# A change to a kernel

A Trainium2 kernel in Tile for eight cores. Each change is traced through the code before it is run; then its result is given, and at the end why.

## The inputs

From the reference program:

~~~python
kernel_name = 'mk_macaron_d1_jaxref_r8_1ec511'
~~~

The reference program's inputs, by name, type and shape, before any split over the cores:

~~~text
L0_attn_x: bfloat16 [2, 512, 512]
L0_attn_norm_w: bfloat16 [512]
L0_attn_in_proj_w: bfloat16 [18560, 512]
L0_attn_conv_w: bfloat16 [10240, 4]
L0_attn_conv_b: bfloat16 [10240]
L0_attn_dt_bias: bfloat16 [128]
L0_attn_A_log: bfloat16 [128]
L0_attn_Dp: bfloat16 [128]
L0_attn_gnorm_w: bfloat16 [8192]
L0_attn_out_proj_w: bfloat16 [512, 8192]
L0_ffn_A: bfloat16 [8, 16, 512]
L0_ffn_B: bfloat16 [8, 512, 16]
L0_ffn_Wr: bfloat16 [8, 512]
L0_ffn_br: bfloat16 [8]
~~~

## The kernel

This version passes the check below. Parts that the changes do not touch are left out, as marked.

~~~python
import ml_dtypes
import numpy as np
from concourse import bass, mybir
BF = mybir.dt.bfloat16
F16 = mybir.dt.float16
F32 = mybir.dt.float32
ACT = mybir.ActivationFunctionType
ALU = mybir.AluOpType
AX = mybir.AxisListType
GROUPS = [list(range(8))]
EPS = 1e-5
NEG = -30000.0
A_FLOOR = -75.0
NRAW = 6
NREP = 5
def input_shard_spec():
    m = ("core_a", "core_b", "hbm")
    return {
        "L0_attn_x": (None, m, None),
        "L0_attn_dt_bias": (m,),
        "L0_attn_A_log": (m,),
        "L0_attn_Dp": (m,),
        "L0_attn_gnorm_w": (m,),
        "L0_attn_out_proj_w": (None, m),
    }
def _tables():
    t = {}
    t["ident"] = np.eye(128).astype(ml_dtypes.bfloat16)
    t["idr"] = np.repeat(np.eye(32), 4, axis=0).astype(ml_dtypes.bfloat16)
    t["ident16"] = np.eye(128).astype(np.float16)
    k = np.arange(128)
    t["tri"] = (k[:, None] <= k[None, :]).astype(np.float32)
    t["mask"] = (k[None, :] >= k[:, None]).astype(ml_dtypes.bfloat16)
    mv = np.zeros((128, 16, 128), np.float16)
    for p in range(2):
        for h in range(16):
            mv[p * 16 + h, h, :] = 1
    half = np.arange(64)
    mv[64:, :, :] = np.where((k // 2)[None, :] < half[:, None], NEG, 0.0).astype(np.float16)[:, None, :]
    t["mv"] = mv.reshape(128, 2048)
    st = np.zeros((128, 128), np.float16)
    st[32:64] = 1
    st[64:] = ((k // 2)[None, :] == half[:, None]).astype(np.float16)
    t["st"] = st
    sel = np.zeros((128, 4, 64), np.float32)
    for e in range(4):
        sel[k, e, e * 16 + k % 16] = 1
    rsel = np.zeros((128, 128), np.float32)
    pick = np.zeros((128, 64), np.float32)
    for tok in range(64):
        row = tok // 16 * 32 + tok % 16
        rsel[64 + tok, row] = 1
        pick[row, tok] = 1
    t["pick"] = pick
    t["pad"] = np.concatenate([rsel, pick, -pick], axis=1).astype(ml_dtypes.bfloat16)
    t["sel"] = sel.reshape(128, 256).astype(ml_dtypes.bfloat16)
    return t
def kernel(tc, ins, outs):
# ... lines 59 to 62 left out
    out = outs[0]
    tabs = {n: nc.inline_tensor(v, name=f"tab_{n}") for n, v in _tables().items()}
    with (
        tc.sbuf_pool(name="const", bufs=1) as cp,
        tc.tile_pool(name="dram", bufs=1, space=bass.MemoryType.DRAM) as dp,
        tc.psum_pool(name="psum", bufs=2) as pp,
    ):
        def ps_mm():
            return pp.tile([128, 512], F32, tag="mm", name="mm")
        def ps_tp(dt=BF, shape=(128, 1024)):
            return pp.tile(list(shape), dt, tag="tp", name="tp")
        def ps_q():
            return pp.tile([128, 512], F32, tag="q", name="q", bufs=4)
        early = tc.sbuf_pool(name="early", bufs=1)
        ep = early.__enter__()
        x0 = cp.tile([128, 512], BF, name="x0")
        nc.sync.dma_start(out=x0[:], in_=x_in[:, :, :].rearrange("b t d -> (b t) d"))
        an = ep.tile([128, 512], BF, name="an")
        nc.sync.dma_start(out=an[:], in_=ins["L0_ffn_A"][:, :, :].rearrange("h r d -> (h r) d"))
        bnat = ep.tile([128, 4, 8, 16], BF, name="bnat")
        for q in range(4):
            nc.sync.dma_start(
                out=bnat[:, q],
                in_=ins["L0_ffn_B"][:, q * 128 : (q + 1) * 128, :].rearrange("h p r -> p h r"),
            )
        pid = nc.sync.partition_id()
        ident = cp.tile([128, 128], BF, name="ident")
        nc.scalar.dma_start(out=ident[:], in_=tabs["ident"][:, :])
        wrn = ep.tile([8, 512], BF, name="wrn")
        nc.scalar.dma_start(out=wrn[:], in_=ins["L0_ffn_Wr"][:, :])
        nc.scalar.preload_act_table_set("natural_log_exp_and_others")
        br_b = cp.tile([128, 8], BF, name="br_b")
        nc.gpsimd.dma_start(out=br_b[:], in_=ins["L0_ffn_br"][:].partition_broadcast(128))
        nwb = ep.tile([128, 512], BF, name="nwb")
        nc.gpsimd.dma_start(out=nwb[:], in_=ins["L0_attn_norm_w"][:].partition_broadcast(128))
        dtb = cp.tile([128, 16], F32, name="dtb")
        nc.gpsimd.dma_start(out=dtb[:], in_=ins["L0_attn_dt_bias"][:].partition_broadcast(128))
        alog = cp.tile([128, 16], F32, name="alog")
        nc.gpsimd.dma_start(out=alog[:], in_=ins["L0_attn_A_log"][:].partition_broadcast(128))
        wdn = ep.tile([16, 512], BF, name="wdn")
        nc.sync.dma_start(out=wdn[:], in_=w_in[bass.ds(pid * 16 + 18432, 16), :])
        wn = []
        wn78 = cp.tile([128, 4, 2, 512], BF, tag="big", name="wn78")
        def load_w(pr):
            t = wn78[:, pr - 7] if pr > 6 else ep.tile([128, 2, 512], BF, name=f"wn{pr}")
            wn.append(t)
            if pr == 0:
                nc.sync.dma_start(out=t[:, 0], in_=w_in[bass.ds(pid * 128 + 16384, 128), :])
                return nc.sync.dma_start(out=t[:, 1], in_=w_in[bass.ds(pid * 128 + 17408, 128), :])
            base = 8192 + (pr - 1) * 256 if pr < 5 else (pr - 5) * 256
            return nc.sync.dma_start(
                out=t if pr > 6 else t[:], in_=w_in[bass.ds(pid * 1024 + base, 256), :].rearrange("(j p) d -> p j d", p=128)
            )
        for pr in range(7):
            load_w(pr)
            if pr == 4:
                tri = cp.tile([128, 128], F32, name="tri")
                nc.sync.dma_start(out=tri[:], in_=tabs["tri"][:, :])
        eps = cp.tile([128, 1], F32, name="eps")
        nc.vector.memset(eps[:], EPS)
        eps2 = cp.tile([128, 1], F32, name="eps2")
        nc.vector.memset(eps2[:], EPS * EPS)
        one = cp.tile([128, 1], F32, name="one")
        nc.vector.memset(one[:], 1.0)
        onebf = cp.tile([128, 1], BF, name="onebf")
        nc.vector.memset(onebf[:], 1.0)
        ones = cp.tile([128, 128], F32, name="ones")
        nc.gpsimd.memset(ones[:], 1.0)
        onesb = cp.tile([128, 128], BF, name="onesb")
        nc.gpsimd.memset(onesb[:], 1.0)
        zeros = cp.tile([128, 128], BF, name="zeros")
        nc.gpsimd.memset(zeros[:], 0.0)
        E = mybir.EngineType
        sched = tc.manual_schedule(engines={E.PE, E.Activation, E.DVE, E.SP})
        sched.__enter__()
        def small(shape, name, dt=F32):
            return cp.tile(shape, dt, tag=f"sm_{name}", name=name, bufs=1)
        awt = cp.tile([128, 4, 136], BF, name="awt")
        bf8 = cp.tile([128, 512], BF, name="bf8")
# ... lines 142 to 193 left out
        wT = cp.tile([128, 4, 2320], BF, tag="wT", name="wT")
        def w_dt():
            tp = pp.tile([128, 1024], BF, tag="q", name="wtp", bufs=4)
            for k in range(4):
                nc.tensor.transpose(tp[:, k * 16 : (k + 1) * 16], wdn[:, k * 128 : (k + 1) * 128], ident[0:16, 0:16])
            nc.scalar.copy(wT[:, :, 2304:2320], tp[:, 0:64].rearrange("p (k c) -> p k c", k=4))
        def w_pair(pr, act, later=False):
            tp = pp.tile([128, 1024], BF, tag="q", name="wtp", bufs=4)
            tv = tp[:].rearrange("p (k c) -> p k c", k=4)
            for jj in range(2):
                for k in range(4):
                    nc.tensor.transpose(
                        tv[:, k, jj * 128 : (jj + 1) * 128], wn[pr][:, jj, k * 128 : (k + 1) * 128], ident[:]
                    )
            def evac():
                (nc.scalar.copy if act else nc.vector.tensor_copy)(wT[:, :, pr * 256 : (pr + 1) * 256], tv)
            return evac if later else evac()
        woT = cp.tile([128, 8, 512], BF, name="woT")
        def w_out_pair(kk):
            tp = pp.tile([128, 1024], BF, tag="q", name="wtp", bufs=4)
# ... lines 214 to 226 left out
        def ln_stats(parts, r, key=""):
            s6 = small([128, 2, 6], "s6" + key)[:, 0 : len(parts)]
            mv2 = small([128, 2], "mv2" + key)
            for i, part in enumerate(parts):
                nc.vector.bn_stats(s6[r, i], part)
            nc.vector.bn_aggr(mv2[r], s6[r])
            return mv2
        def rsqrt(src, r, name, **kw):
            ln = small([128, 1], "l" + name)
            rt = small([128, 1], name)
            nc.scalar.activation(ln[r], src, ACT.Ln, **kw)
            nc.scalar.activation(rt[r], ln[r], ACT.Exp, scale=-0.5)
            return rt
# ... lines 240 to 255 left out
        tp = pp.tile([128, 1024], BF, tag="mm", name="mm")
# ... lines 257 to 268 left out
        po = ps_mm()
        nc.tensor.matmul(po[:], ident[:], x0[:], start=True, stop=False)
        w_dt()
        tp = ps_tp()
        nc.tensor.transpose(tp[:, 0:128], low[:], ident[:])
        lt = small([128, 128], "lt", BF)
        nc.vector.tensor_copy(lt[:], tp[:, 0:128])
        nc.tensor.matmul(po[:], lt[:], bf8[:], start=False, stop=True)
        w0 = w_pair(0, True, later=True)
        mv2 = ln_stats([po[:]], full)
        h = ep.tile([128, 512], BF, name="h")
        s = rsqrt(mv2[:, 1:2], full, "s", scale=1.0 + EPS, bias=eps2[:])
        diag = ep.tile([128, 128], BF, name="diag")
        nc.scalar.activation(diag[:], ident[:], ACT.Copy, scale=s[:])
        for i in range(2):
            sl = slice(i * 256, (i + 1) * 256)
            nc.vector.scalar_tensor_tensor(
                out=h[:, sl], in0=po[:, sl], scalar=mv2[:, 0:1], in1=nwb[:, sl], op0=ALU.subtract, op1=ALU.mult
            )
        w1 = w_pair(1, True, later=True)
        hmine = cp.tile([128, 2, 4, 64], BF, name="hmine")
        for i in range(2):
            tp = ps_tp(F32, (128, 512))
            for k in range(2):
                kk = 2 * i + k
                nc.tensor.matmul(
                    tp[:, k * 128 : (k + 1) * 128], h[:, kk * 128 : (kk + 1) * 128], diag[:], start=True, stop=True
                )
            trigger = (nc.scalar.copy if i else nc.vector.tensor_copy)(
                hmine[:, :, 2 * i : 2 * i + 2, :].rearrange("p b k t -> p k b t"),
                tp[:, 0:256].rearrange("p (k b t) -> p k b t", k=2, b=2),
# ... lines 300 to 303 left out
        w_pair(3, False)
        rstd = rsqrt(mv2[:, 1:2], full, "rstd", bias=eps[:])
        rp = small([128, 1], "rp")
        nc.vector.tensor_scalar(out=rp[:], in0=rstd[:], scalar1=1.0, scalar2=None, op0=ALU.add)
        rm = small([128, 1], "rm")
        nc.vector.tensor_scalar(
            out=rm[:], in0=rstd[:], scalar1=mv2[:, 0:1], scalar2=-1.0, op0=ALU.mult, op1=ALU.mult
        )
        res = cp.tile([128, 512], F32, name="res")
        nc.vector.tensor_scalar(
            out=res[:], in0=po[:], scalar1=rp[:], scalar2=rm[:], op0=ALU.mult, op1=ALU.add
        )
        w_pair(4, True)
        w_pair(5, False)
        trigger = trigger.ins
        def after_gather(dma):
            tc.add_manual_dep(
                dma.ins,
                trigger.name,
                mybir.DependencyInfo(mybir.DependencyClass.Sync, mybir.DependencyReason.DATA),
                reason="the gather goes first on the DMA engines",
            )
        def gtab(shape, dt, name, src, rows=slice(0, 128), pool=None):
            t = (pool or cp).tile(shape, dt, name=name)
            after_gather(nc.sync.dma_start(out=t[rows], in_=src))
            return t
        sttab = gtab([128, 128], F16, "sttab", tabs["st"][:, :])
        mktab = gtab([128, 128], F16, "mktab", tabs["mv"][64:128, 0:128], slice(64, 128))
        mvboth = cp.tile([128, 2, 16, 128], F16, tag="mv", name="mvboth")
        mvs = [mvboth[:, i] for i in range(2)]
        for t in mvs:
            after_gather(nc.sync.dma_start(out=t[0:32], in_=tabs["mv"][0:32, :].rearrange("p (h i) -> p h i", h=16)))
        mvtab = gtab(
            [64, 16, 128], F16, "mvtab", tabs["mv"][0:32, :].rearrange("p (h i) -> p h i", h=16), slice(32, 64)
        )
        ident16 = gtab([128, 128], F16, "ident16", tabs["ident16"][:, :])
        st = cp.tile([128, 8, 128], F16, name="st")
        for pr in range(7, 9):
            after_gather(load_w(pr))
        hT = cp.tile([128, 2, 8, 4, 64], BF, tag="hT", name="hT")
        with tc.collective(replica_groups=GROUPS, shared_outs=[hT[:]], sems=8) as cc:
            for b in range(2):
                inc = cc.remote_dma_broadcast_einops(
                    hT[:, b], hmine[:, b], remote_sem=cc.sems[b], repeat="R p k t -> S p R k t"
                )
            for b in range(2):
                cc.wait_inc(cc.sems[b], inc, acquire=[hT[:, b]])
        res_hi = cp.tile([128, 512], BF, name="res_hi")
        nc.gpsimd.tensor_copy(res_hi[64:128], res[64:128])
        res_lo = cp.tile([128, 512], BF, name="res_lo")
        nc.gpsimd.tensor_tensor(out=res_lo[64:128], in0=res[64:128], in1=res_hi[64:128], op=ALU.subtract)
        nega = cp.tile([128, 16], F32, name="nega")
        nc.scalar.activation(nega[:], alog[:], ACT.Exp)
        raws = []
        for i in range(NRAW):
            t = cp.tile([128, 515], BF, name=f"raw{i}")
            nc.gpsimd.memset(t[:, 0:3], 0.0)
            raws.append(t)
        nc.gpsimd.tensor_copy(st[:], sttab[:].unsqueeze(1).to_broadcast([128, 8, 128]))
        for t in mvs:
            nc.gpsimd.tensor_copy(t[64:128], mktab[64:128].unsqueeze(1).to_broadcast([64, 16, 128]))
        def dt_chain():
            pd = ps_mm()
            for q in range(8):
                b, c = divmod(q, 4)
                for hh in range(2):
                    for k in range(4):
                        nc.tensor.matmul(
                            pd[hh * 64 : (hh + 1) * 64, q * 16 : (q + 1) * 16],
                            hT[:, b, 2 * c + hh, k, :],
                            wT[:, k, 2304:2320],
                            start=k == 0,
                            stop=k == 3,
                        )
            pdv = pd[:, 0:128].rearrange("p (q h) -> p q h", q=8)
            z = dtile("dz")
            nc.vector.tensor_tensor(out=z[:], in0=pdv, in1=dtb[:].unsqueeze(1).to_broadcast([128, 8, 16]), op=ALU.add)
            az = dtile("daz")
            nc.scalar.activation(az[:], z[:], ACT.Abs)
            nc.scalar.activation(az[:], az[:], ACT.Exp, scale=-1.0)
            nc.scalar.activation(az[:], az[:], ACT.Ln, bias=one[:])
            yield
            dtv = dtile("dtv")
            nc.vector.scalar_tensor_tensor(out=dtv[:], in0=z[:], scalar=0.0, in1=az[:], op0=ALU.max, op1=ALU.add)
            av = dtile("av")
            nc.vector.tensor_tensor(
                out=av[:], in0=dtv[:], in1=nega[:].unsqueeze(1).to_broadcast([128, 8, 16]), op=ALU.mult
            )
            nc.vector.tensor_scalar(out=av[:], in0=av[:], scalar1=-1.0, scalar2=A_FLOOR, op0=ALU.mult, op1=ALU.max)
            lndt = dtile("lndt")
            nc.vector.tensor_scalar(out=lndt[:], in0=dtv[:], scalar1=1e-18, scalar2=None, op0=ALU.max)
            nc.scalar.activation(lndt[:], lndt[:], ACT.Ln)
            yield
            pc = ps_tp(F32, (128, 512))
            avf = av[:].rearrange("p q h -> p (q h)")
            nc.tensor.matmul(pc[:, 0:128], tri[:], avf, start=True, stop=True)
            nc.tensor.matmul(pc[:, 128:256], ones[:], avf, start=True, stop=True)
            pcv = pc[:, 0:256].rearrange("p (s q h) -> p s q h", s=2, q=8)
            yield
            acs = dtile("acs")
            nc.vector.tensor_copy(acs[:], pcv[:, 0])
            jp = dtile("jp")
            nc.vector.tensor_tensor(out=jp[:], in0=lndt[:], in1=acs[:], op=ALU.subtract)
            pk = wp.tile([128, 8, 64], F16, name="pk")
            nc.vector.tensor_copy(pk[:, :, 0:16], jp[:])
            nc.vector.tensor_tensor(out=pk[:, :, 16:32], in0=jp[:], in1=pk[:, :, 0:16], op=ALU.subtract)
            nc.vector.tensor_copy(pk[:, :, 32:48], acs[:])
            nc.vector.tensor_tensor(out=pk[:, :, 48:64], in0=acs[:], in1=pk[:, :, 32:48], op=ALU.subtract)
            ei = dtile("ei", BF)
            nc.scalar.activation(ei[:], acs[:], ACT.Exp)
            nc.scalar.activation(dA[:], pcv[:, 1], ACT.Exp)
            nc.vector.tensor_tensor(out=dec[:], in0=jp[:], in1=pcv[:, 1], op=ALU.add)
            yield
            tpe = ps_tp()
            for q in range(8):
                nc.tensor.transpose(tpe[0:16, q * 128 : (q + 1) * 128], ei[:, q, :], ident[:])
            tpk = [pp.tile([128, 1024], F16, tag="q", name="tpk", bufs=4) for _ in range(2)]
            for q in range(8):
                nc.tensor.transpose(tpk[q // 4][0:64, (q % 4) * 128 : (q % 4 + 1) * 128], pk[:, q, :], ident16[:])
            for i in range(2):
                sl = slice(i * 4, i * 4 + 4)
                nc.scalar.copy(ipT[32:64, sl], tpk[i][32:64, 0:512].rearrange("p (q j) -> p q j", q=4))
                i, sl = 1 - i, slice(4 - i * 4, 8 - i * 4)
                nc.vector.tensor_copy(st[0:32, sl], tpk[i][0:32, 0:512].rearrange("p (q j) -> p q j", q=4))
            nc.scalar.activation(dec[:], dec[:], ACT.Exp)
            eT = wp.tile([128, 16, 128], BF, tag="E", name="eT", bufs=3)[0:16, 0:8]
            nc.scalar.copy(eT[:], tpe[0:16, :].rearrange("p (q j) -> p q j", q=8))
            nc.sync.dma_start(out=e_d[:, :, :].rearrange("q h i -> h q i"), in_=eT[:])
        def rhs_h(k, b):
            return hT[:, b, :, k, :]
        def in_proj(j, b, ps):
            for k in range(4):
                nc.tensor.matmul(
                    ps[:].rearrange("p (r t) -> p r t", r=8),
                    wT[:, k, j * 128 : (j + 1) * 128],
                    rhs_h(k, b),
                    start=k == 0,
                    stop=k == 3,
                )
            return ps
        raw_d = {}
        count = [0]
        def pre_conv(j, b, act=False):
            ps = in_proj(j, b, ps_mm())
            raw = raws[count[0] % NRAW]
            count[0] += 1
            (nc.scalar.copy if act else nc.vector.tensor_copy)(raw[:, 3:515], ps[:])
            d = dp.tile([32, 4, 515], BF, name=f"raw_d{j}_{b}")
            nc.sync.dma_start(out=d[:, :, :].rearrange("c g t -> g c t"), in_=raw[:])
            raw_d[j, b] = d
        reps = {}
        def load_rep(j, b):
            d = raw_d[j, b][:, :, :]
            t = wp.tile([128, 2060], BF, tag="rep", name="rep", bufs=NREP)
            nc.sync.dma_start(
                out=t[:, 0:2057], in_=bass.AP(d.tensor, d.offset, [[2060, 32], [1, 4], [1, 2057]])
            )
            reps[j, b] = t
        def conv(j, b, dst):
            ps = ps_mm()
            t = reps[j, b]
            for g in range(4):
                nc.tensor.matmul(
                    ps[g * 32 : (g + 1) * 32, :],
                    dg[:, j * 4 + g, :],
                    t[:, g * 515 : g * 515 + 512],
                    start=True,
                    stop=True,
                )
            nc.scalar.activation(dst, ps[:], ACT.Silu, bias=cb[:, j : j + 1])
        bcT = cp.tile([128, 2, 2, 512], BF, name="bcT")
        btok = cp.tile([128, 2, 3, 128], BF, name="btok")
        cbm = cp.tile([128, 2, 4, 128], BF, name="cbm")
        def bc_stage(b):
            tp = ps_tp()
            for c in range(3):
                nc.tensor.transpose(tp[:, c * 128 : (c + 1) * 128], bcT[:, b, 0, c * 128 : (c + 1) * 128], ident[:])
            nc.vector.tensor_copy(btok[:, b], tp[:, 0:384].rearrange("p (c n) -> p c n", c=3))
            ps = ps_tp(F32, (128, 512))
            for c in range(4):
                sl = slice(c * 128, (c + 1) * 128)
                nc.tensor.matmul(ps[:, sl], bcT[:, b, 0, sl], bcT[:, b, 1, sl], start=True, stop=True)
            nc.vector.tensor_tensor(
                out=cbm[:, b],
                in0=ps[:].rearrange("p (c i) -> p c i", c=4),
                in1=mask[:].unsqueeze(1).to_broadcast([128, 4, 128]),
                op=ALU.mult,
            )
        hidT = [cp.tile([128, 512], BF, name=f"hidT{j}") for j in range(8)]
        hid = [cp.tile([128, 4, 1024], BF, tag="hid0", name="hid0")]
        sg = [cp.tile([128, 8, 512], BF, tag="sg0", name="sg0")]
        def hid_tok(j, b):
            tp = ps_tp()
            for c in range(4):
                nc.tensor.transpose(tp[:, c * 128 : (c + 1) * 128], hidT[j][:, c * 128 : (c + 1) * 128], ident[:])
            nc.vector.tensor_copy(
                hid[b][:, :, j * 128 : (j + 1) * 128], tp[:, 0:512].rearrange("p (c n) -> p c n", c=4)
            )
        def gate(j, b):
            ps = in_proj(10 + j, b, ps_mm() if b else ps_q())
            nc.scalar.activation(
                sg[b][:, j].rearrange("p (t r i) -> p r t i", r=8, t=4),
                ps[:].rearrange("p (r t i) -> p r t i", r=8, t=4),
                ACT.Silu,
            )
        M = [[None] * 4, [None] * 4]
        Cs = [[None] * 4, [None] * 4]
        prev = [[[None, None] for _ in range(4)] for _ in range(2)]
        hs_of = {}
        def seg_rows(q):
            nc.vector.tensor_tensor(
                out=mvs[q % 2][32:64],
                in0=mvtab[32:64],
                in1=ipT[32:64, q].unsqueeze(1).to_broadcast([32, 16, 128]),
                op=ALU.mult,
            )
        def seg(q):
            b, c = divmod(q, 4)
            m = wp.tile([128, 16, 128], BF, tag="M", name="M", bufs=8)
            M[b][c] = m
            for n in range(4):
                ps = ps_q()
                nc.tensor.matmul(ps[:], st[:, q, :], mvs[q % 2][:, n * 4 : (n + 1) * 4, :], start=True, stop=True)
                nc.scalar.activation(m[:, n * 4 : (n + 1) * 4, :], ps[:].rearrange("p (h i) -> p h i", h=4), ACT.Exp)
        def mask_cb(b, c):
            m = M[b][c]
            nc.vector.tensor_tensor(
                out=m[:], in0=m[:], in1=cbm[:, b, c].unsqueeze(1).to_broadcast([128, 16, 128]), op=ALU.mult
            )
        def scaled_c_load(b, c):
            e = wp.tile([128, 16, 128], BF, tag="E", name="E", bufs=3)
            nc.sync.dma_start(out=e[:], in_=e_d[4 * b + c].partition_broadcast(128))
            Cs[b][c] = e
        def scaled_c(b, c, eng=None):
            e = Cs[b][c]
            (eng or nc.vector).tensor_tensor(
                out=e[:],
                in0=e[:],
                in1=bcT[:, b, 1, c * 128 : (c + 1) * 128].unsqueeze(1).to_broadcast([128, 16, 128]),
                op=ALU.mult,
            )
        def state_scale(b, c, n):
            hs = wp.tile([128, 8, 64], BF, tag="hs", name="hs", bufs=3)
            hs_of[b, c, n] = hs
            nc.gpsimd.tensor_tensor(
                out=hs[:],
                in0=hid[b][:, c, n * 512 : (n + 1) * 512].rearrange("p (h e) -> p h e", h=8),
                in1=dec[:, 4 * b + c, n * 8 : (n + 1) * 8].unsqueeze(2).to_broadcast([128, 8, 64]),
                op=ALU.mult,
            )
        def state(b, c, n):
            if c > 0:
                t = wp.tile([128, 8, 64], BF, tag="pvt", name="pvt", bufs=2)
                nc.gpsimd.tensor_tensor(
                    out=t[:],
                    in0=prev[b][c][n][:].rearrange("p (h e) -> p h e", h=8),
                    in1=dA[:, 4 * b + c, n * 8 : (n + 1) * 8].unsqueeze(2).to_broadcast([128, 8, 64]),
                    op=ALU.mult,
                )
            pv = wp.tile([128, 512], BF, tag=f"prev{n}", name="prev", bufs=3)
            ps = ps_q()
            nc.tensor.matmul(
                ps[:], btok[:, b, c], hs_of[b, c, n][:].rearrange("p h e -> p (h e)"), start=True, stop=True
            )
            if c == 0:
                nc.vector.tensor_copy(pv[:], ps[:])
            else:
                nc.vector.tensor_tensor(
                    out=pv[:], in0=ps[:], in1=t[:].rearrange("p h e -> p (h e)"), op=ALU.add
                )
            prev[b][c + 1][n] = pv
        sq = {}
        def ymix(b, j):
            y = ps_q()
            for c in range(4):
                for kind in range(2 if c else 1):
                    for hh in range(2):
                        hd = 2 * j + hh
                        o = y[hh * 64 : (hh + 1) * 64, c * 128 : (c + 1) * 128]
                        cols = slice(hd * 64, (hd + 1) * 64)
                        if kind:
                            lhs = prev[b][c][j // 4][:, (hd % 8) * 64 : (hd % 8 + 1) * 64]
                        else:
                            lhs = hid[b][:, c, cols]
                        rhs = (M[b][c], Cs[b][c])[kind]
                        nc.tensor.matmul(o, lhs, rhs[:, hd, :], start=kind == 0, stop=kind == (1 if c else 0))
            yd = wp.tile([128, 512], BF, tag="yd", name="yd", bufs=2)
            nc.vector.scalar_tensor_tensor(
# ... lines 592 to 599 left out
        def square(b, j):
            t = wp.tile([128, 512], BF, tag="sq", name="sq", bufs=3)
            nc.scalar.activation(t[:], sg[b][:, j], ACT.Square)
            sq[b, j] = t
        def sumsq(b, j, pq):
            if j == 0:
                nc.tensor.matmul(pq[:, 0:4], zeros[:], zeros[:, 0:4], start=True, stop=False)
            for tt in range(4):
                nc.tensor.matmul(
                    pq[:, tt : tt + 1],
                    sq[b, j][:, tt * 128 : (tt + 1) * 128],
                    onesb[:, 0:1],
                    start=False,
                    stop=j == 7 and tt == 3,
                )
        def tok(t, j, tt):
            return t[:, j, tt * 128 : (tt + 1) * 128]
        def rms(pq):
            lr = small([128, 4], "lr")
            rr = small([128, 4], "rr")
            nc.scalar.activation(lr[:], pq[:, 0:4], ACT.Ln, scale=1.0 / 1024, bias=eps[:])
            nc.scalar.activation(rr[:], lr[:], ACT.Exp, scale=-0.5)
            return rr
        def exchange(rb, send, stream):
            with tc.collective(replica_groups=GROUPS, shared_outs=[rb], sems=1, stream=stream) as cc:
                (rs,) = cc.sems
                inc = cc.remote_dma_broadcast_einops(
                    rb, send, remote_sem=rs, rearrange="R (S i) t f -> S (R i) t f"
                )
                cc.wait_inc(rs, inc, acquire=[rb])
        def final_last(x2, ps_out):
# ... lines 631 to 633 left out
            h0 = slice(0, 256)
            def residual(dst, rows, sl):
                for i, part in enumerate((res_hi, res_lo)):
                    for hf in range(2):
                        nc.tensor.matmul(
                            dst[hf][rows, h0], sl, part[64:128, cols[hf]], start=i == 0, stop=False
                        )
            def ranks(dst, hf):
                for e in range(4):
                    nc.tensor.matmul(
                        dst[hf][r, h0], sel[:, e, :], rall[:, 1, e, cols[hf]], start=False, stop=False
                    )
# ... lines 646 to 673 left out
            pv = ps_mm()
            nc.tensor.matmul(pv[r, 0:1], pick[:], mv2[:, 1:2], start=True, stop=True)
            rstd = rsqrt(pv[r, 0:1], r, "rstdf", bias=eps[r])
            pl = ps_tp(F32, (128, 512))
            for k in range(4):
                nc.tensor.matmul(pl[r, 0:136], zt[:, k], awt[:, k, :], start=k == 0, stop=k == 3)
            low = ffn_low(pl, rstd, 0, 64, "f")
            ranks(xo, 1)
            tp = ps_tp()
            nc.tensor.transpose(tp[:, 0:64], low[r], ident[r, r])
            lt = small([128, 64], "ltf", BF)
            nc.vector.tensor_copy(lt[:], tp[:, 0:64])
            for hf in range(2):
                nc.tensor.matmul(xo[hf][r, h0], lt[:], bf8[:, cols[hf]], start=False, stop=True)
            fs = small([64, 2, 256], "fsf", BF)
            nc.vector.tensor_copy(fs[:, 0], xo[0][r, h0])
            nc.scalar.copy(fs[:, 1], xo[1][r, h0])
            fp = cp.tile([64, 2, 8, 256], BF, tag="hid0", name="fp")
            with tc.collective(replica_groups=GROUPS, shared_outs=[fp[:]], sems=2, stream="f1") as cc:
# ... lines 693 to 698 left out
            for hf in range(2):
                nc.sync.dma_start(out=out[1, :, cols[hf]].rearrange("(r p) f -> p r f", p=64), in_=fp[:, hf])
        x2 = res
        fsend = cp.tile([128, 512], BF, name="fsend")
        def final(b):
            r = slice(b * 64, (b + 1) * 64)
            ps = ps_tp(F32, (128, 512))
            for g in range(2):
                for e in range(2):
                    o = b * 64 + g * 32
                    nc.tensor.matmul(
                        ps[o : o + 32, :], sel[:, e, 0:32], rall[:, b, 2 * g + e, :], start=e == 0, stop=e == 1
                    )
            nc.vector.tensor_tensor(out=x2[r], in0=ps[r, :], in1=res[r], op=ALU.add)
            got = []
            yield from ffn(x2, b * 64, 64, got)
            nc.vector.tensor_tensor(out=fsend[r], in0=got[0][r, :], in1=x2[r], op=ALU.add)
            with tc.collective(replica_groups=GROUPS, shared_outs=[fin[r]], sems=1, stream="f0") as cc:
                (rs,) = cc.sems
                inc = cc.remote_dma_broadcast_einops(fin[r], fsend[r], remote_sem=rs, repeat="R p f -> S p R f")
                cc.wait_inc(rs, inc, acquire=[fin[r]])
            nc.sync.dma_start(out=out[b].rearrange("(r p) f -> p r f", p=64), in_=fin[r])
        pre_conv(0, 0)
        pre_conv(1, 0)
        w_pair(6, True)
        early.__exit__(None, None, None)
        late = tc.sbuf_pool(name="late", bufs=1, reuse_waits="tile")
        wp = late.__enter__()
        def dtile(name, dt=F32):
            return wp.tile([128, 8, 16], dt, name=name)
        dA = cp.tile([128, 8, 16], F32, name="dA")
        dec = cp.tile([128, 8, 16], F32, name="dec")
        e_d = dp.tile([8, 16, 128], BF, name="e_d")
        ipT = wp.tile([64, 8, 128], F16, name="ipT")
        dtc = dt_chain()
        next(dtc)
        cwr = cp.tile([128, 40], BF, name="cwr")
        cbb = cp.tile([128, 10], BF, name="cbb")
        for off, mul, j, n in ((8192, 128, 0, 1), (9216, 128, 1, 1), (0, 1024, 2, 8)):
            rows = bass.ds(pid * mul + off, n * 128)
            nc.sync.dma_start(
                    out=cwr[:, j * 4 : (j + n) * 4],
                    in_=ins["L0_attn_conv_w"][rows, :].rearrange("(a c) i -> (c i) a", c=32),
                )
            nc.sync.dma_start(
                    out=cbb[:, j : j + n], in_=ins["L0_attn_conv_b"][rows].rearrange("(j p) -> p j", p=128)
                )
        idr = cp.tile([128, 32], BF, name="idr")
        nc.sync.dma_start(out=idr[:], in_=tabs["idr"][:, :])
        mask = cp.tile([128, 128], BF, name="mask")
        nc.sync.dma_start(out=mask[:], in_=tabs["mask"][:, :])
        gnb = cp.tile([128, 8], BF, name="gnb")
        nc.sync.dma_start(out=gnb[:], in_=ins["L0_attn_gnorm_w"][:].rearrange("(k p) -> p k", p=128))
        dcb = cp.tile([128, 8], BF, name="dcb")
        for hh in range(2):
            nc.sync.dma_start(
                    out=dcb[hh * 64 : (hh + 1) * 64, :],
                    in_=ins["L0_attn_Dp"][:].rearrange("(j t) -> t j", t=2)[hh].partition_broadcast(64),
                )
        pad = cp.tile([128, 256], BF, name="pad")
        nc.sync.dma_start(out=pad[:], in_=tabs["pad"][:, :])
        pick = cp.tile([128, 64], F32, name="pick")
        nc.sync.dma_start(out=pick[:], in_=tabs["pick"][:, :])
        sel = cp.tile([128, 4, 64], BF, name="sel")
        nc.sync.dma_start(out=sel[:], in_=tabs["sel"][:, :].rearrange("p (e m) -> p e m", e=4))
        dg = cp.tile([128, 40, 32], BF, name="dg")
        nc.gpsimd.tensor_tensor(
            out=dg[:],
            in0=idr[:].unsqueeze(1).to_broadcast([128, 40, 32]),
            in1=cwr[:].unsqueeze(2).to_broadcast([128, 40, 32]),
            op=ALU.mult,
        )
        cb = cp.tile([128, 10], F32, name="cb")
        nc.gpsimd.tensor_copy(cb[:], cbb[:])
        gn = cp.tile([128, 8], F32, name="gn")
        nc.gpsimd.tensor_copy(gn[:], gnb[:])
        dcol = cp.tile([128, 8], F32, name="dcol")
        nc.gpsimd.tensor_copy(dcol[:], dcb[:])
        pre_conv(0, 1)
        next(dtc)
        pre_conv(1, 1)
        w7 = w_pair(7, True, later=True)
        w8 = w_pair(8, True, later=True)
        w7()
        next(dtc)
        next(dtc)
        w8()
        load_rep(0, 0)
        pre_conv(2, 0)
        pre_conv(3, 0, act=True)
        next(dtc, None)
        load_rep(1, 0)
        seg_rows(0)
        pre_conv(4, 0)
        seg_rows(1)
        pre_conv(5, 0, act=True)
        won = cp.tile([128, 4, 1024], BF, tag="big", name="won")
        nc.sync.dma_start(out=won[:], in_=w_out[:, :].rearrange("(q p) k -> p q k", p=128))
        load_rep(0, 1)
        load_rep(1, 1)
        for q in range(8):
            if 0 < q < 7:
                seg_rows(q + 1)
            seg(q)
            pre_conv(*((6 + q, 0) if q < 4 else (q - 2, 1)))
            if q == 2:
                for c in range(1, 4):
                    scaled_c_load(0, c)
        load_rep(2, 0)
        load_rep(3, 0)
        nc.scalar.preload_act_table_set("silu_and_others")
        gate(0, 0)
        gate(1, 0)
        conv(0, 0, bcT[:, 0, 0])
        conv(1, 0, bcT[:, 0, 1])
        load_rep(4, 0)
        load_rep(5, 0)
        gate(2, 0)
        bc_stage(0)
        conv(0, 1, bcT[:, 1, 0])
        conv(1, 1, bcT[:, 1, 1])
        load_rep(6, 0)
        load_rep(7, 0)
        gate(3, 0)
        bc_stage(1)
        for j in range(8):
            conv(2 + j, 0, hidT[j][:])
            if j < 6:
                load_rep(*((8 + j, 0) if j < 2 else (j, 1)))
            if j < 4:
                gate(4 + j, 0)
            else:
                pre_conv(j + 2, 1, act=True)
            if j:
                hid_tok(j - 1, 0)
            if j < 4:
                w_out_pair(2 * j)
            if j == 4:
                state_scale(0, 0, 0)
                state_scale(0, 1, 0)
            if j >= 5:
                state(0, j - 5, 0)
            if j == 6:
                state_scale(0, 2, 0)
            if j % 2 == 0:
                mask_cb(0, j // 2)
            elif j < 6:
                scaled_c(0, (j + 1) // 2)
        hid_tok(7, 0)
        state_scale(0, 0, 1)
        state_scale(0, 1, 1)
        hid.append(cp.tile([128, 4, 1024], BF, tag="big", name="hid1"))
        sg.append(cp.tile([128, 8, 512], BF, tag="mv", name="sg1"))
        pq = ps_q()
        for j in range(9):
            if 1 <= j <= 3:
                state(0, j - 1, 1)
                if j == 2:
                    state_scale(0, 2, 1)
            if j < 8:
                ymix(0, j)
                gate(j, 1)
                conv(2 + j, 1, hidT[j][:])
                if j < 4:
                    load_rep(6 + j, 1)
# ... lines 864 to 883 left out
        rall = cp.tile([128, 2, 4, 512], BF, tag="wT", name="rall")
        fin = cp.tile([128, 8, 512], BF, tag="hT", name="fin")
        send = wp.tile([128, 2060], BF, tag="rep", name="send", bufs=NREP)
        sendv = send[:, 0:2048].rearrange("p (t f) -> p t f", t=4)
        for tt in range(4):
            ps = ps_mm()
            for j in range(8):
                nc.tensor.matmul(ps[:], tok(sg[0], j, tt), woT[:, j, :], start=j == 0, stop=j == 7)
            if tt == 0:
                sumsq(0, 7, pq)
                rr = rms(pq)
            nc.scalar.activation(sendv[:, tt], ps[:], ACT.Copy, scale=rr[:, tt : tt + 1])
            if tt == 0:
                scaled_c(1, 1)
                scaled_c(1, 2)
            else:
                state(1, tt - 1, 1)
                if tt == 2:
# ... lines 902 to 908 left out
        fin0 = final(0)
        acc = [ps_mm(), ps_mm(), ps_q()]
        pq = ps_q()
        def out_step(j):
            for tt in range(3):
                nc.tensor.matmul(acc[tt][:], tok(sg[1], j, tt), woT[:, j, :], start=j == 0, stop=j == 7)
            sumsq(1, j, pq)
# ... lines 916 to 929 left out
        for _ in fin0:
# ... lines 931 to 942 left out
        send = wp.tile([128, 2060], BF, tag="rep", name="send", bufs=NREP)
# ... lines 944 to 946 left out
        for i, (src, dst, tt) in enumerate(parts):
# ... lines 948 to 958 left out
        for _ in final_last([ps_mm(), ps_mm()], ps_q):
# ... lines 960 to 963 left out
~~~

## The check

Each version is built for the chip and then run in the instruction-level simulator with its race detector on. The run must end, and the outputs must be finite and agree with the reference within bounds. A version can fail by a data race, a semaphore race, a deadlock, NaN or inf, wrong values, a read of memory that it has not written, or a refusal by the build. The simulator fills memory that was never written with NaN and refuses most reads of bytes that still belong to an earlier tile. Tile gives a tile its slot at its first write; tiles of one tag take their slots in the order in which the code first writes them, while other ready work may be reordered; a deadlock over slots is found when the kernel is built.

## Change 1, to the kernel above

~~~diff
--- before.py
+++ after.py
@@ -10,7 +10,7 @@
 GROUPS = [list(range(8))]
 EPS = 1e-5
 NEG = -30000.0
-A_FLOOR = -75.0
+A_FLOOR = -25.0
 NRAW = 6
 NREP = 5
 def input_shard_spec():
@@ -31,17 +31,16 @@
     k = np.arange(128)
     t["tri"] = (k[:, None] <= k[None, :]).astype(np.float32)
     t["mask"] = (k[None, :] >= k[:, None]).astype(ml_dtypes.bfloat16)
-    mv = np.zeros((128, 16, 128), np.float16)
-    for p in range(2):
-        for h in range(16):
-            mv[p * 16 + h, h, :] = 1
-    half = np.arange(64)
-    mv[64:, :, :] = np.where((k // 2)[None, :] < half[:, None], NEG, 0.0).astype(np.float16)[:, None, :]
-    t["mv"] = mv.reshape(128, 2048)
-    st = np.zeros((128, 128), np.float16)
-    st[32:64] = 1
-    st[64:] = ((k // 2)[None, :] == half[:, None]).astype(np.float16)
-    t["st"] = st
+    r, s = k % 32, k // 32 % 2
+    m = np.where(r >= 16, 16 * s + r - 15, -1)
+    ind = np.zeros((128, 2, 4))
+    for pair in range(2):
+        ind[:, pair] = ((r[:, None] % 4 == np.arange(4)) & ((r < 16) & (s == pair))[:, None]) | (r >= 16)[:, None]
+    t["ind"] = ind.reshape(128, 8).astype(np.float16)
+    t["ji"] = np.stack([(r < 8) | (r >= 16), (r >= 8) & (r < 16)], axis=1).astype(np.float32)
+    t["jcon"] = (k[:, None] // 4 == m[None, :]).astype(np.float16)
+    icon = np.where(k[None, :] // 4 < m[:, None], NEG, 0.0)
+    t["icon"] = np.where((r < 8)[:, None], 1.0, np.where((r >= 16)[:, None], icon, 0.0)).astype(np.float16)
     sel = np.zeros((128, 4, 64), np.float32)
     for e in range(4):
         sel[k, e, e * 16 + k % 16] = 1
@@ -327,15 +326,10 @@
             t = (pool or cp).tile(shape, dt, name=name)
             after_gather(nc.sync.dma_start(out=t[rows], in_=src))
             return t
-        sttab = gtab([128, 128], F16, "sttab", tabs["st"][:, :])
-        mktab = gtab([128, 128], F16, "mktab", tabs["mv"][64:128, 0:128], slice(64, 128))
-        mvboth = cp.tile([128, 2, 16, 128], F16, tag="mv", name="mvboth")
-        mvs = [mvboth[:, i] for i in range(2)]
-        for t in mvs:
-            after_gather(nc.sync.dma_start(out=t[0:32], in_=tabs["mv"][0:32, :].rearrange("p (h i) -> p h i", h=16)))
-        mvtab = gtab(
-            [64, 16, 128], F16, "mvtab", tabs["mv"][0:32, :].rearrange("p (h i) -> p h i", h=16), slice(32, 64)
-        )
+        ind = gtab([128, 8], F16, "ind", tabs["ind"][:, :])
+        jcon = gtab([128, 128], F16, "jcon", tabs["jcon"][:, :])
+        icon = gtab([128, 128], F16, "icon", tabs["icon"][:, :])
+        ji = gtab([128, 2], F32, "ji", tabs["ji"][:, :])
         ident16 = gtab([128, 128], F16, "ident16", tabs["ident16"][:, :])
         st = cp.tile([128, 8, 128], F16, name="st")
         for pr in range(7, 9):
@@ -359,9 +353,8 @@
             t = cp.tile([128, 515], BF, name=f"raw{i}")
             nc.gpsimd.memset(t[:, 0:3], 0.0)
             raws.append(t)
-        nc.gpsimd.tensor_copy(st[:], sttab[:].unsqueeze(1).to_broadcast([128, 8, 128]))
-        for t in mvs:
-            nc.gpsimd.tensor_copy(t[64:128], mktab[64:128].unsqueeze(1).to_broadcast([64, 16, 128]))
+        pk = cp.tile([128, 8, 128], F16, name="pk")
+        nc.gpsimd.tensor_copy(pk[:], jcon[:].unsqueeze(1).to_broadcast([128, 8, 128]))
         def dt_chain():
             pd = ps_mm()
             for q in range(8):
@@ -404,11 +397,13 @@
             nc.vector.tensor_copy(acs[:], pcv[:, 0])
             jp = dtile("jp")
             nc.vector.tensor_tensor(out=jp[:], in0=lndt[:], in1=acs[:], op=ALU.subtract)
-            pk = wp.tile([128, 8, 64], F16, name="pk")
-            nc.vector.tensor_copy(pk[:, :, 0:16], jp[:])
-            nc.vector.tensor_tensor(out=pk[:, :, 16:32], in0=jp[:], in1=pk[:, :, 0:16], op=ALU.subtract)
-            nc.vector.tensor_copy(pk[:, :, 32:48], acs[:])
-            nc.vector.tensor_tensor(out=pk[:, :, 48:64], in0=acs[:], in1=pk[:, :, 32:48], op=ALU.subtract)
+            pkv = pk[:].rearrange("p q (n r) -> p q n r", n=4)
+            jpv = jp[:].rearrange("p q (n h) -> p q n h", n=4)
+            acv = acs[:].rearrange("p q (n h) -> p q n h", n=4)
+            nc.vector.tensor_copy(pkv[:, :, :, 0:4], jpv)
+            nc.vector.tensor_tensor(out=pkv[:, :, :, 4:8], in0=jpv, in1=pkv[:, :, :, 0:4], op=ALU.subtract)
+            nc.vector.tensor_copy(pkv[:, :, :, 8:12], acv)
+            nc.vector.tensor_tensor(out=pkv[:, :, :, 12:16], in0=acv, in1=pkv[:, :, :, 8:12], op=ALU.subtract)
             ei = dtile("ei", BF)
             nc.scalar.activation(ei[:], acs[:], ACT.Exp)
             nc.scalar.activation(dA[:], pcv[:, 1], ACT.Exp)
@@ -419,12 +414,24 @@
                 nc.tensor.transpose(tpe[0:16, q * 128 : (q + 1) * 128], ei[:, q, :], ident[:])
             tpk = [pp.tile([128, 1024], F16, tag="q", name="tpk", bufs=4) for _ in range(2)]
             for q in range(8):
-                nc.tensor.transpose(tpk[q // 4][0:64, (q % 4) * 128 : (q % 4 + 1) * 128], pk[:, q, :], ident16[:])
+                nc.tensor.transpose(tpk[q // 4][:, (q % 4) * 128 : (q % 4 + 1) * 128], pk[:, q, :], ident16[:])
             for i in range(2):
-                sl = slice(i * 4, i * 4 + 4)
-                nc.scalar.copy(ipT[32:64, sl], tpk[i][32:64, 0:512].rearrange("p (q j) -> p q j", q=4))
-                i, sl = 1 - i, slice(4 - i * 4, 8 - i * 4)
-                nc.vector.tensor_copy(st[0:32, sl], tpk[i][0:32, 0:512].rearrange("p (q j) -> p q j", q=4))
+                for eng, a in (("v", i), ("s", 1 - i)):
+                    sl = slice(a * 4, a * 4 + 4)
+                    src = tpk[a][:, 0:512].rearrange("p (q j) -> p q j", q=4)
+                    if eng == "v":
+                        nc.vector.scalar_tensor_tensor(
+                            out=mvT[:, sl],
+                            in0=src,
+                            scalar=ji[:, 1:2],
+                            in1=icon[:].unsqueeze(1).to_broadcast([128, 4, 128]),
+                            op0=ALU.mult,
+                            op1=ALU.add,
+                        )
+                    else:
+                        nc.scalar.activation(st[:, sl], src, ACT.Identity, scale=ji[:, 0:1], bias=ji[:, 1:2])
+                if i == 0:
+                    seg_rows(0)
             nc.scalar.activation(dec[:], dec[:], ACT.Exp)
             eT = wp.tile([128, 16, 128], BF, tag="E", name="eT", bufs=3)[0:16, 0:8]
             nc.scalar.copy(eT[:], tpe[0:16, :].rearrange("p (q j) -> p q j", q=8))
@@ -510,20 +517,27 @@
         Cs = [[None] * 4, [None] * 4]
         prev = [[[None, None] for _ in range(4)] for _ in range(2)]
         hs_of = {}
+        mvs = {}
         def seg_rows(q):
+            mvs[q] = wp.tile([128, 8, 128], F16, tag="mv", name="mv", bufs=3)
             nc.vector.tensor_tensor(
-                out=mvs[q % 2][32:64],
-                in0=mvtab[32:64],
-                in1=ipT[32:64, q].unsqueeze(1).to_broadcast([32, 16, 128]),
+                out=mvs[q][:],
+                in0=mvT[:, q].unsqueeze(1).to_broadcast([128, 8, 128]),
+                in1=ind[:].unsqueeze(2).to_broadcast([128, 8, 128]),
                 op=ALU.mult,
             )
         def seg(q):
             b, c = divmod(q, 4)
             m = wp.tile([128, 16, 128], BF, tag="M", name="M", bufs=8)
             M[b][c] = m
-            for n in range(4):
-                ps = ps_q()
-                nc.tensor.matmul(ps[:], st[:, q, :], mvs[q % 2][:, n * 4 : (n + 1) * 4, :], start=True, stop=True)
+            banks = [ps_q() if (4 * q + n) % 6 < 4 else ps_tp(F32, (128, 512)) for n in range(4)]
+            for pair in range(2):
+                for g in range(2):
+                    r = slice(64 * g, 64 * g + 64)
+                    nc.tensor.matmul(
+                        banks[2 * pair + g][:], st[r, q, :], mvs[q][r, 4 * pair : 4 * pair + 4], start=True, stop=True
+                    )
+            for n, ps in zip((0, 2, 1, 3), banks):
                 nc.scalar.activation(m[:, n * 4 : (n + 1) * 4, :], ps[:].rearrange("p (h i) -> p h i", h=4), ACT.Exp)
         def mask_cb(b, c):
             m = M[b][c]
@@ -729,7 +743,7 @@
         dA = cp.tile([128, 8, 16], F32, name="dA")
         dec = cp.tile([128, 8, 16], F32, name="dec")
         e_d = dp.tile([8, 16, 128], BF, name="e_d")
-        ipT = wp.tile([64, 8, 128], F16, name="ipT")
+        mvT = wp.tile([128, 8, 128], F16, name="mvT")
         dtc = dt_chain()
         next(dtc)
         cwr = cp.tile([128, 40], BF, name="cwr")
@@ -788,22 +802,24 @@
         pre_conv(3, 0, act=True)
         next(dtc, None)
         load_rep(1, 0)
-        seg_rows(0)
+        seg_rows(1)
         pre_conv(4, 0)
-        seg_rows(1)
-        pre_conv(5, 0, act=True)
         won = cp.tile([128, 4, 1024], BF, tag="big", name="won")
         nc.sync.dma_start(out=won[:], in_=w_out[:, :].rearrange("(q p) k -> p q k", p=128))
         load_rep(0, 1)
         load_rep(1, 1)
+        convs = [(j, 0) for j in range(5, 10)] + [(j, 1) for j in range(2, 10)]
         for q in range(8):
-            if 0 < q < 7:
-                seg_rows(q + 1)
+            if q < 6:
+                seg_rows(q + 2)
             seg(q)
-            pre_conv(*((6 + q, 0) if q < 4 else (q - 2, 1)))
+            for _ in range(2 if q % 2 else 1):
+                pre_conv(*convs.pop(0))
             if q == 2:
                 for c in range(1, 4):
                     scaled_c_load(0, c)
+        for jb in convs:
+            pre_conv(*jb)
         load_rep(2, 0)
         load_rep(3, 0)
         nc.scalar.preload_act_table_set("silu_and_others")
@@ -827,8 +843,6 @@
                 load_rep(*((8 + j, 0) if j < 2 else (j, 1)))
             if j < 4:
                 gate(4 + j, 0)
-            else:
-                pre_conv(j + 2, 1, act=True)
             if j:
                 hid_tok(j - 1, 0)
             if j < 4:
@@ -848,7 +862,7 @@
         state_scale(0, 0, 1)
         state_scale(0, 1, 1)
         hid.append(cp.tile([128, 4, 1024], BF, tag="big", name="hid1"))
-        sg.append(cp.tile([128, 8, 512], BF, tag="mv", name="sg1"))
+        sg.append(cp.tile([128, 8, 512], BF, name="sg1"))
         pq = ps_q()
         for j in range(9):
             if 1 <= j <= 3:
~~~

### Trace

1. Hunks in order.
 - `A_FLOOR` goes from -75 to -25.
 - Tables `mv` and `st` become `ind` [128,8], `ji` [128,2], `jcon` and `icon` [128,128].
 - The loads of `sttab`, `mktab`, `mvboth` and `mvtab` become four `gtab` loads; cp tag `mv` disappears.
 - `pk` moves to cp as [128,8,128], prefilled by GpSimd from `jcon`; the prefills of `st` and `mvs` go.
 - The `pk` writes use `pkv` in 32-column groups.
 - The transposes use 128 output partitions; `st` comes from ACT, `mvT` from DVE, and `seg_rows(0)` runs inside `dt_chain`.
 - `seg_rows` allocates wp tag `mv` (bufs=3); `seg` uses K=64 matmuls and banks from tags `q` and `tp`.
 - `ipT` becomes `mvT`.
 - The seg loop runs two rows ahead, and all `pre_conv` calls come before the gates.
 - `sg1` gets its own cp slot.

2. Floor and mask granularity. Can an unmasked upper entry overflow? `icon` is NEG where `i//4 < m`, and `jcon` is one-hot where `j//4 == m`. Pairs left to `mask_cb` lie in one block of four, so j-i is at most 3 and the exponent is at most 3·25 = 75 plus ln dt. The old pairs gave 1·75. exp(75) is about 4e32, finite in bf16, and multiplies to 0. A clamped decay is now e^-25, about 1e-11, which is negligible. acs reaches at most 3200 in magnitude, inside fp16 range.

3. Index m. For r=16..31, s=0 gives m=1..16 and s=1 gives 17..32. Each 64-row half holds m=1..32. Token j=0..3 has block 0, which finds no row; it needs no NEG, since no i lies in an earlier block. j=127 has block 31, found at s=1, r=30. Block m=32 is never hit. Rows with r<16 have m=-1, so `jcon` is 0 there. The causal mask is complete.

4. `pk` layout. Column n·32+r holds jp hi (0:4), jp lo (4:8), acs hi (8:12) and acs lo (12:16) for heads 4n..4n+3, with `jcon` in 16:32. The GpSimd prefill covers all 128 columns and DVE overwrites r<16. Tile tracks that write-after-write on one tile, so it is ordered. Each `tensor_tensor` has views (q,n,4), three free dimensions, where q and n of `pkv` even merge (4·32=128). Every operand is in SBUF and starts at partition 0.

5. Transposes and evacuation. Each `tpk` tile is fp16, 2 KiB, one bank, with four 128-column outputs. The fp16 output matches the fp16 input. For i=0, DVE reads tpk[0] into `mvT[:,0:4]` and ACT reads tpk[1] into `st[:,4:8]`; for i=1 they swap. All eight q of both targets are written on 128 partitions, so removing the `st` prefill leaves no hole. Could DVE and ACT collide when they swap? Tile serialises same-bank accesses by two engines. `scalar_tensor_tensor` has one PSUM tensor input; its fp32 pointer scalar and `icon` are SBUF at partition 0.

6. Values. `ji[:,0]` is 1 for r<8 or r>=16, and `ji[:,1]` is 1 for r=8..15. Thus `st` is jp, jp, 1, 1, then one-hot; `mvT` is 1, 1, acs hi, acs lo, then `icon`. Everything multiplied by 0 is finite. For head h, `ind` keeps r%4==h within s==pair: rows h, 4+h, 8+h and 12+h. The sum is jp_j + acs_i + NEG·(block test), as intended. `ACT.Identity` is one of the cheap functions, which the Trainium skill on ScalarE says every set carries as filler.

7. `seg` order. Rows 64g with pair p carry head group n=2g+p. banks[0..3] are (p,g)=(0,0),(0,1),(1,0),(1,1), so n=0,2,1,3, matching `zip((0, 2, 1, 3), banks)`. The moving operand is [64,4,128], 512 columns, one fp32 bank. `lhsT` and `rhs` both start at 0 or 64, legal row positions.

8. Do two row tiles share a bank? The PSUM page of the Trainium skill makes different row tiles in one bank collide. g=0 and g=1 always go to separate live tiles, hence separate banks. On reuse, ACT's Exp lies between the old and new matmul. Slots: q=0 takes four `q`; q=1 takes tp,tp,q,q; q=2 takes q,q,tp,tp; q=7 (28..31, mod 6 = 4,5,0,1) takes tp,tp,q,q. No seg needs more than four `q` or two `tp`, and PSUM stays 2+2+4 banks.

9. Earlier users of those slots: `pc` is read by the `acs` copy, the `dA` Exp and the `dec` add, `tpe` is read by the `eT` copy, `tpk` by step 5, and the w7/w8 tiles by `w7()` and `w8()`. All of these reads precede seg(0) in code, so neither PE nor ACT waits on something later.

10. `mv` ring of three. `seg_rows(0)` runs in the generator after `mvT[:,0:4]`; `seg_rows(1)` after it ends; at q=0 row 2 is the third. At q=1 row 3 needs slot 0, freed by seg(0), already issued. At q=5 row 7 waits for seg(4). q=6,7 add none. DVE waits on PE's seg(q-1), while that seg waits only for earlier DVE and ACT instructions. No cycle forms.

11. Names. `seg_rows`, `mvs` and `mvT` are bound before the final generator resume. There are four yields: the first `next`, three more, and `next(dtc, None)` runs the tail. `seg_rows(0)` therefore precedes seg(0).

12. `pre_conv` list: 5+8=13 entries. Eight trips take 1,2,1,2,1,2,1,2 = 12; the trailing loop takes (9,1). Earlier calls cover j=0..4 for b=0 and j=0,1 for b=1, so all 20 exist once. `load_rep(2,0)` to `(9,1)` follow their stores. The `raws` ring still has six tiles, and reuse waits on tracked DMA reads. wT columns to 1280 (pairs 0..4) and both hT halves exist by then.

13. SP order. Stores now stand before `load_rep(3,0)`, which waits for conv(0,0) to free one of five `rep` slots; conv(0,0) needs only already-issued loads. No later store is stranded. The E ring (eT, then three loads) is as before.

14. Space. cp loses 256+256+4096 and gains 32+256+256+32+2048 with padding: -1984 B; sg1's 8192 replaces the old `mv` 8192. wp loses 1024+2048 and gains 2048+6144: +5120 B. Net +3136 B. Does it fit? Visible wp: M 32768, rep 20640, E 12288, hs 3072, pvt 2048, prev 6144, yd 2048, sq 3072, dtiles 3584, ei 256, mv 6144, mvT 2048 = 94112 B. Visible large cp tiles come to about 111500 B, and printed small tiles to roughly 2500 B. That is about 208100 B of about 208 KiB. Tiles in left-out lines (ffn, final_last, ymix and the setup) are not countable, so the exact total cannot be formed; the visible part fits with under 5 KiB spare. This stays an open risk, not a finding.

15. Weighing. No printed line shows a wrong index, an unwritten read, an unordered access or a slot cycle. The riskiest new access is the pair of row-tiled matmuls, closed by `banks[2 * pair + g][:]`, which gives each its own bank. The remaining doubt is 3 KiB of extra SBUF in a nearly full memory. The forecast is that the version passes, with a refusal for space as the likeliest failure.

Verdict before the run: it passes the check (chance of passing: 75 in 100).

### Result

The version passed the check.

## Why change 1 passed

A near version produced NaN or inf:

~~~text
concourse.bass_interp.WorkerFailure: Worker process crashed during simulation: 1 (exit code 1), 2 (exit code 1), 3 (exit code 1), 4 (exit code 1), 5 (exit code 1), 6 (exit code 1), 7 (exit code 1), 8 (exit code 1)
Worker 1 raised bass_rust.NonfiniteError: dt.float32@q_641_set:[[512, 128], [1, 512]]_acted has 32004 nonfinite elements, 48.834228515625%
(The other workers' errors are in this exception's `raised`, and on stderr.)
~~~

From that version to this one (the hunks that bear on the fault; one other is left out):

~~~diff
--- before.py
+++ after.py
@@ -10,6 +10,6 @@
 GROUPS = [list(range(8))]
 EPS = 1e-5
-BIG = 1e30
-A_FLOOR = -75.0
+NEG = -30000.0
+A_FLOOR = -25.0
 NRAW = 6
 NREP = 5
@@ -32,7 +32,14 @@
     t["tri"] = (k[:, None] <= k[None, :]).astype(np.float32)
     t["mask"] = (k[None, :] >= k[:, None]).astype(ml_dtypes.bfloat16)
-    r = k % 32
-    t["ind"] = ((r[:, None] % 4 == np.arange(4)) & (r[:, None] < 16)).astype(np.float16)
-    t["ji"] = np.stack([r < 8, (r >= 8) & (r < 16)], axis=1).astype(np.float32)
+    r, s = k % 32, k // 32 % 2
+    m = np.where(r >= 16, 16 * s + r - 15, -1)
+    ind = np.zeros((128, 2, 4))
+    for pair in range(2):
+        ind[:, pair] = ((r[:, None] % 4 == np.arange(4)) & ((r < 16) & (s == pair))[:, None]) | (r >= 16)[:, None]
+    t["ind"] = ind.reshape(128, 8).astype(np.float16)
+    t["ji"] = np.stack([(r < 8) | (r >= 16), (r >= 8) & (r < 16)], axis=1).astype(np.float32)
+    t["jcon"] = (k[:, None] // 4 == m[None, :]).astype(np.float16)
+    icon = np.where(k[None, :] // 4 < m[:, None], NEG, 0.0)
+    t["icon"] = np.where((r < 8)[:, None], 1.0, np.where((r >= 16)[:, None], icon, 0.0)).astype(np.float16)
     sel = np.zeros((128, 4, 64), np.float32)
     for e in range(4):
@@ -320,5 +327,7 @@
             after_gather(nc.sync.dma_start(out=t[rows], in_=src))
             return t
-        ind = gtab([128, 4], F16, "ind", tabs["ind"][:, :])
+        ind = gtab([128, 8], F16, "ind", tabs["ind"][:, :])
+        jcon = gtab([128, 128], F16, "jcon", tabs["jcon"][:, :])
+        icon = gtab([128, 128], F16, "icon", tabs["icon"][:, :])
         ji = gtab([128, 2], F32, "ji", tabs["ji"][:, :])
         ident16 = gtab([128, 128], F16, "ident16", tabs["ident16"][:, :])
@@ -346,5 +355,5 @@
             raws.append(t)
         pk = cp.tile([128, 8, 128], F16, name="pk")
-        nc.gpsimd.memset(pk[:], 0.0)
+        nc.gpsimd.tensor_copy(pk[:], jcon[:].unsqueeze(1).to_broadcast([128, 8, 128]))
         def dt_chain():
             pd = ps_mm()
@@ -412,6 +421,11 @@
                     src = tpk[a][:, 0:512].rearrange("p (q j) -> p q j", q=4)
                     if eng == "v":
-                        nc.vector.tensor_scalar(
-                            out=mvT[:, sl], in0=src, scalar1=ji[:, 1:2], scalar2=ji[:, 0:1], op0=ALU.mult, op1=ALU.add
+                        nc.vector.scalar_tensor_tensor(
+                            out=mvT[:, sl],
+                            in0=src,
+                            scalar=ji[:, 1:2],
+                            in1=icon[:].unsqueeze(1).to_broadcast([128, 4, 128]),
+                            op0=ALU.mult,
+                            op1=ALU.add,
                         )
                     else:
@@ -518,10 +532,12 @@
             M[b][c] = m
             banks = [ps_q() if (4 * q + n) % 6 < 4 else ps_tp(F32, (128, 512)) for n in range(4)]
-            for n, ps in enumerate(banks):
-                r = slice(32 * n, 32 * n + 32)
-                nc.tensor.matmul(ps[:], st[r, q, :], mvs[q][r], start=True, stop=True)
-            for n, ps in enumerate(banks):
+            for pair in range(2):
+                for g in range(2):
+                    r = slice(64 * g, 64 * g + 64)
+                    nc.tensor.matmul(
+                        banks[2 * pair + g][:], st[r, q, :], mvs[q][r, 4 * pair : 4 * pair + 4], start=True, stop=True
+                    )
+            for n, ps in zip((0, 2, 1, 3), banks):
                 nc.scalar.activation(m[:, n * 4 : (n + 1) * 4, :], ps[:].rearrange("p (h i) -> p h i", h=4), ACT.Exp)
-            nc.gpsimd.tensor_scalar(out=m[:], in0=m[:], scalar1=BIG, scalar2=None, op0=ALU.min)
         def mask_cb(b, c):
             m = M[b][c]
~~~

The easiest place to break was `Exp` on entries above the diagonal, where jp_j + acs_i grows as i falls behind j. `mask_cb` zeroes them only after the exponential.

The near version has no block mask. It writes inf first and trims it afterwards with `scalar1=BIG ... op0=ALU.min`. The message counts 32004 nonfinite values in a 128×512 tile marked `acted`, likely the output of this `Exp` on a `q` bank. Four heads have 4·8128 = 32512 entries with i < j. Removing the 4·127 = 508 at distance 1 leaves exactly 32004. That fits decays near the floor of -75: about 75 at distance 1, about 150 at distance 2, past fp32's limit near 88.7.

This version adds `NEG` inside the exponent wherever `k[None, :] // 4 < m[:, None]`, paired with the one-hot `jcon`. Unmasked upper pairs lie within one block of four, at most 3·25 = 75 plus ln dt. The old kernel used blocks of two with -75.

The deciding rule comes from the message: a nonfinite activation result is itself an error, so a later clamp or mask cannot excuse it. Whether the clamp would rescue the values on a chip is not run.

The trace in hindsight. Steps 2 and 3 decided it: blocks of four with a floor of -25 give 75, and m covers blocks 1 to 31. Steps 6 and 7 confirm that each mask row meets its own half and head group. Step 2 names "plus ln dt" without bounding it. Staying below 88.7 needs ln dt under about 13.7, and the finite run settles that for these inputs.

Step 14 could not count tiles in left-out lines and kept space as an open doubt; the accepted build settles it.

To carry over. When a change alters a mask block or a decay floor ahead of an `Exp`, multiply the floor by the largest distance left unmasked and compare it with fp32's exponent limit. A clamp after the `Exp` does not count, because the simulator rejects the inf where it is produced.
